# A change to a kernel

A Trainium2 kernel in raw Bass. Each change is traced through the code before it is run; then its result is given, and at the end why.

## The kernel

This version passes the check below.

~~~python
import concourse.bass as bass
from concourse import mybir
from contextlib import ExitStack
def build_deep_fm(nc, dense, sparse, table, w1x, w2t, b2c, fwc, wlx, out):
    fp32 = mybir.dt.float32
    i32 = mybir.dt.int32
    ALU = mybir.AluOpType
    ACT = mybir.ActivationFunctionType
    AX = mybir.AxisListType
    P = 128
    B, DS = dense.shape
    F = sparse.shape[1]
    CATS = table.shape[0] // F
    W = table.shape[1]
    E = W - 1
    H1 = w1x.shape[1]
    H2 = w2t.shape[1]
    HC = H1 // P
    TILES = B // P
    X = w1x.shape[0]
    LAG = 4
    ctx = ExitStack()
    with ctx:
        def sb(name, shape, dt=fp32):
            return ctx.enter_context(nc.sbuf_tensor(name, shape, dt))
        def pb(name, shape):
            return ctx.enter_context(nc.psum_tensor(name, shape, fp32))
        def sem(name):
            return ctx.enter_context(nc.semaphore(name))
        idx_raw = sb("idx_raw", [P, TILES * F], i32)
        idx_low = sb("idx_low", [P, TILES * F], i32)
        idx_wrap = sb("idx_wrap", [P, TILES * F], i32)
        idx_clip = sb("idx_clip", [P, TILES * F], i32)
        field_base = sb("field_base", [P, TILES, F], i32)
        row_idx = sb("row_idx", [P, TILES * F], i32)
        idx_now = [sb(f"idx_now{k}", [P, F], i32) for k in range(LAG)]
        rows = [sb(f"rows{k}", [P, F * W]) for k in range(LAG)]
        squares = sb("squares", [P, LAG, F * E])
        sum_sq = sb("sum_sq", [P, LAG, E])
        sum_emb = sb("sum_emb", [P, LAG, W])
        half_sq = sb("half_sq", [P, LAG, E])
        dense_sb = sb("dense_sb", [P, TILES * DS])
        x = sb("x", [P, LAG, P])
        xT = sb("xT", [X, LAG, P])
        h1 = sb("h1", [P, LAG, HC * P])
        h2 = sb("h2", [P, LAG, P])
        y = sb("y", [P, TILES])
        ident = sb("ident", [P, P])
        w1_sb = sb("w1_sb", [X, H1])
        w2_sb = sb("w2_sb", [P, HC, H2])
        b2_sb = sb("b2_sb", [H2, 1])
        fw_sb = sb("fw_sb", [H2, 1])
        wl_sb = sb("wl_sb", [X, 1])
        xT_ps = [pb(f"xT_ps{i}", [P, P]) for i in range(2)]
        h1_ps = [pb(f"h1_ps{i}", [P, HC * P]) for i in range(2)]
        h2_ps = [pb(f"h2_ps{i}", [H2, P]) for i in range(2)]
        y_ps = [pb(f"y_ps{i}", [P, 1]) for i in range(2)]
        idx_in = sem("idx_in")
        dense_in = sem("dense_in")
        weights_in = sem("weights_in")
        base_made = sem("base_made")
        ident_made = sem("ident_made")
        idx_step = sem("idx_step")
        idx_set = sem("idx_set")
        gathered = [sem(f"gathered{k}") for k in range(LAG)]
        squared = sem("squared")
        reduced = sem("reduced")
        x_fixed = sem("x_fixed")
        pooled_half = sem("pooled_half")
        x_made = sem("x_made")
        xT_done = sem("xT_done")
        xT_copied = sem("xT_copied")
        h1_done = sem("h1_done")
        h1_made = sem("h1_made")
        h2_done = sem("h2_done")
        h2_made = sem("h2_made")
        y_done = sem("y_done")
        y_made = sem("y_made")
        stored = sem("stored")
        block = ctx.enter_context(nc.Block())
        @block.sync
        def _(sp):
            sp.dma_start(idx_raw[:, :], sparse.rearrange("(p t) f -> p (t f)", p=P)).then_inc(idx_in, 16)
            sp.dma_start(dense_sb[:, :], dense.rearrange("(p t) d -> p (t d)", p=P)).then_inc(dense_in, 16)
            sp.dma_start(w1_sb[:, :], w1x).then_inc(weights_in, 16)
            sp.dma_start(w2_sb[:, :, :], w2t.rearrange("(c p) n -> p c n", p=P)).then_inc(weights_in, 16)
            sp.dma_start(b2_sb[:, :], b2c).then_inc(weights_in, 16)
            sp.dma_start(fw_sb[:, :], fwc).then_inc(weights_in, 16)
            sp.dma_start(wl_sb[:, :], wlx).then_inc(weights_in, 16)
            sp.wait_ge(y_made, TILES)
            sp.dma_start(out.rearrange("(p t) o -> p (t o)", p=P), y[:, :]).then_inc(stored, 16)
            sp.wait_ge(stored, 16)
        @block.gpsimd
        def _(pool):
            pool.iota(field_base[:, :, :], pattern=[[0, TILES], [CATS, F]], base=0,
                      channel_multiplier=0).then_inc(base_made, 1)
            pool.memset(ident[:, :], 0.0).then_inc(ident_made, 1)
            pool.wait_ge(ident_made, 1)
            pool.affine_select(out=ident[:, :], in_=ident[:, :], compare_op=ALU.not_equal, fill=1.0,
                               base=0, pattern=[[-1, P]], channel_multiplier=1).then_inc(ident_made, 1)
            with pool.Fori(0, TILES // LAG) as g:
                for k in range(LAG):
                    pool.wait_ge(idx_set, g * LAG + (k + 1))
                    pool.nop(nofuse=True)
                    for f in range(F):
                        pool.indirect_dma_start(
                            out=rows[k][:, f * W:(f + 1) * W], out_offset=None,
                            in_=table[:, :],
                            in_offset=bass.IndirectOffsetOnAxis(ap=idx_now[k][:, f:f + 1], axis=0),
                        ).then_inc(gathered[k], 16)
        @block.vector
        def _(dve):
            dve.wait_ge(idx_in, 16)
            nc.vector.tensor_scalar(idx_low[:, :], idx_raw[:, :], CATS - 1, None, ALU.min).then_inc(idx_step, 1)
            dve.wait_ge(idx_step, 1)
            nc.vector.tensor_scalar(idx_wrap[:, :], idx_low[:, :], 0, CATS, ALU.is_lt, ALU.mult).then_inc(idx_step, 1)
            dve.wait_ge(idx_step, 2)
            nc.vector.tensor_tensor(idx_clip[:, :], idx_low[:, :], idx_wrap[:, :], ALU.add).then_inc(idx_step, 1)
            dve.wait_ge(idx_step, 3)
            dve.wait_ge(base_made, 1)
            nc.vector.scalar_tensor_tensor(
                row_idx[:, :], idx_clip[:, :], 0, field_base[:, :, :].rearrange("p t f -> p (t f)"),
                ALU.max, ALU.add).then_inc(idx_step, 1)
            dve.wait_ge(idx_step, 4)
            for k in range(LAG):
                nc.vector.tensor_copy(idx_now[k][:, :], row_idx[:, k * F:(k + 1) * F]).then_inc(idx_set, 1)
            dve.wait_ge(dense_in, 16)
            nc.vector.memset(x[:, :, :], 1.0).then_inc(x_fixed, 1)
            def tile(g, k, set_next=True):
                t = g * LAG + k
                dve.wait_ge(gathered[k], (g + 1) * (16 * F))
                nc.vector.tensor_reduce(
                    sum_emb[:, k, :], rows[k][:, :].rearrange("p (f w) -> p w f", w=W),
                    AX.X, ALU.add).then_inc(reduced, 1)
                dve.wait_ge(squared, t + 1)
                nc.vector.tensor_reduce(
                    sum_sq[:, k, :], squares[:, k, :].rearrange("p (f e) -> p e f", e=E),
                    AX.X, ALU.add).then_inc(reduced, 1)
                dve.wait_ge(reduced, 2 * t + 2)
                if set_next:
                    nc.vector.tensor_copy(idx_now[k][:, :],
                                          row_idx[:, bass.ds((t + LAG) * F, F)]).then_inc(idx_set, 1)
                nc.vector.tensor_copy(x[:, k, E:W], sum_emb[:, k, E:W])
                nc.vector.tensor_copy(x[:, k, W:W + DS], dense_sb[:, bass.ds(t * DS, DS)])
                nc.vector.scalar_tensor_tensor(half_sq[:, k, :], sum_emb[:, k, 0:E], 0.5, sum_emb[:, k, 0:E],
                                               ALU.mult, ALU.mult).then_inc(pooled_half, 1)
                dve.wait_ge(pooled_half, t + 1)
                nc.vector.scalar_tensor_tensor(x[:, k, 0:E], sum_sq[:, k, :], -0.5, half_sq[:, k, :],
                                               ALU.mult, ALU.add).then_inc(x_made, 1)
                dve.wait_ge(xT_done, t + 1)
                nc.vector.tensor_copy(xT[:, k, :], xT_ps[k % 2][0:X, :]).then_inc(xT_copied, 1)
            with dve.Fori(0, TILES // LAG - 1) as g:
                for k in range(LAG):
                    tile(g, k)
            for k in range(LAG):
                tile(TILES // LAG - 1, k, set_next=False)
        @block.scalar
        def _(act):
            act.wait_ge(weights_in, 16 * 5)
            def tile(g, k):
                t = g * LAG + k
                act.wait_ge(gathered[k], (g + 1) * (16 * F))
                nc.scalar.activation(
                    squares[:, k, :].rearrange("p (f e) -> p f e", e=E),
                    rows[k][:, :].rearrange("p (f w) -> p f w", w=W)[:, :, 0:E],
                    ACT.Square).then_inc(squared, 1)
                act.wait_ge(h1_done, t + 1)
                nc.scalar.activation(h1[:, k, :], h1_ps[k % 2][:, :], ACT.Relu).then_inc(h1_made, 1)
                act.wait_ge(h2_done, t + 1)
                nc.scalar.activation(h2[:, k, :], h2_ps[k % 2][:, :], ACT.Relu, bias=b2_sb[:, 0:1]).then_inc(h2_made, 1)
                act.wait_ge(y_done, t + 1)
                nc.scalar.activation(y[:, bass.ds(t, 1)], y_ps[k % 2][:, :], ACT.Sigmoid).then_inc(y_made, 1)
            with act.Fori(0, TILES // LAG) as g:
                for k in range(LAG):
                    tile(g, k)
        @block.tensor
        def _(pe):
            pe.wait_ge(ident_made, 2)
            pe.wait_ge(weights_in, 16 * 5)
            def tile(g, k):
                t = g * LAG + k
                pe.wait_ge(x_fixed, 1)
                pe.wait_ge(x_made, t + 1)
                nc.tensor.transpose(xT_ps[k % 2][:, :], x[:, k, :], ident[:, :]).then_inc(xT_done, 1)
                pe.wait_ge(xT_copied, t + 1)
                for c in range(HC):
                    last = nc.tensor.matmul(h1_ps[k % 2][:, c * P:(c + 1) * P], w1_sb[:, c * P:(c + 1) * P],
                                            xT[:, k, :], start=True, stop=True)
                last.then_inc(h1_done, 1)
                pe.wait_ge(h1_made, t + 1)
                for c in range(HC):
                    last = nc.tensor.matmul(h2_ps[k % 2][:, :], w2_sb[:, c, :], h1[:, k, c * P:(c + 1) * P],
                                            start=(c == 0), stop=(c == HC - 1))
                last.then_inc(h2_done, 1)
                nc.tensor.matmul(y_ps[k % 2][:, :], xT[:, k, :], wl_sb[:, :], start=True, stop=False)
                pe.wait_ge(h2_made, t + 1)
                nc.tensor.matmul(y_ps[k % 2][:, :], h2[:, k, :], fw_sb[:, :], start=False, stop=True).then_inc(y_done, 1)
            with pe.Fori(0, TILES // LAG) as g:
                for k in range(LAG):
                    tile(g, k)
def kernel(r_ds_input, r_sp_input, L0_rec_emb_tables, L0_rec_lin_tables, L0_rec_lin_w, L0_rec_lin_b,
           L0_rec_w1, L0_rec_b1, L0_rec_w2, L0_rec_b2, L0_rec_fw, L0_rec_fb):
    import numpy as np
    import concourse.bacc as bacc
    from concourse.bass_utils import run_bass_kernel_spmd
    ds, sp, emb, lin, lin_w, lin_b, w1, b1, w2, b2, fw, fb = (np.asarray(a) for a in (
        r_ds_input, r_sp_input, L0_rec_emb_tables, L0_rec_lin_tables, L0_rec_lin_w, L0_rec_lin_b,
        L0_rec_w1, L0_rec_b1, L0_rec_w2, L0_rec_b2, L0_rec_fw, L0_rec_fb))
    F, C, E = emb.shape
    H1, H2 = w1.shape[0], w2.shape[0]
    zero = np.zeros((1, H1), w1.dtype)
    one = np.ones((1, 1), w1.dtype)
    arrays = {
        "dense": ds,
        "sparse": sp,
        "table": np.concatenate([emb, lin], axis=2).reshape(F * C, E + 1),
        "w1x": np.concatenate([w1.T[:E], zero, w1.T[E:], b1.reshape(1, H1), zero], axis=0),
        "w2t": np.ascontiguousarray(w2.T),
        "b2c": b2.reshape(H2, 1),
        "fwc": fw.reshape(H2, 1),
        "wlx": np.concatenate([zero.reshape(H1, 1)[:E], one, lin_w.T, lin_b.reshape(1, 1), fb.reshape(1, 1)], axis=0),
    }
    nc = bacc.Bacc("TRN2", target_bir_lowering=False, num_devices=1)
    aps = [nc.dram_tensor(n, a.shape, mybir.dt.from_np(a.dtype), kind="ExternalInput").ap()
           for n, a in arrays.items()]
    out = nc.dram_tensor("out", (ds.shape[0], 1), mybir.dt.float32, kind="ExternalOutput").ap()
    build_deep_fm(nc, *aps, out)
    return run_bass_kernel_spmd(nc, [arrays], core_ids=[0]).results[0]["out"]
~~~

## The check

Each version is built for the chip and then run in the instruction-level simulator with its race detector on. The run must end, and the outputs must be finite and agree with the reference within bounds. A version can fail by a data race, a semaphore race, a deadlock, NaN or inf, wrong values, a read of memory that it has not written, or a refusal by the build. The simulator fills memory that was never written with NaN and refuses most reads of bytes that still belong to an earlier tile.

## Change 1, to the kernel above

~~~diff
--- before.py
+++ after.py
@@ -1,8 +1,9 @@
 import concourse.bass as bass
 from concourse import mybir
 from contextlib import ExitStack
-def build_deep_fm(nc, dense, sparse, table, w1x, w2t, b2c, fwc, wlx, out):
+def build_deep_fm(nc, dense, sparse, cols, table, tabs, w1x, w2t, b2c, fwc, wlx, out):
     fp32 = mybir.dt.float32
+    bf16 = mybir.dt.bfloat16
     i32 = mybir.dt.int32
     ALU = mybir.AluOpType
     ACT = mybir.ActivationFunctionType
@@ -18,55 +19,129 @@
     HC = H1 // P
     TILES = B // P
     X = w1x.shape[0]
-    LAG = 4
+    MMF = tabs.shape[0]
+    GF = F - MMF
+    TW = tabs.shape[2]
+    J = P // E
+    HIS = TW // W
+    CHUNKS = HIS // J
+    TB = 4
+    BLOCKS = TILES // TB
+    N = TB * P
+    LO_BITS = 7
+    J_BITS = 2
+    GROUP = 5
+    GROUPS = CHUNKS // GROUP
+    SUB, HI = range(2)
+    assert J == 1 << J_BITS and P == 1 << LO_BITS and CHUNKS % GROUP == 0 and MMF == 4
+    codes_dram = nc.dram_tensor("codes_dram", (2, MMF * TILES, P), bf16).ap()
     ctx = ExitStack()
     with ctx:
         def sb(name, shape, dt=fp32):
             return ctx.enter_context(nc.sbuf_tensor(name, shape, dt))
-        def pb(name, shape):
-            return ctx.enter_context(nc.psum_tensor(name, shape, fp32))
+        def pb(name, shape, dt=fp32):
+            return ctx.enter_context(nc.psum_tensor(name, shape, dt))
         def sem(name):
             return ctx.enter_context(nc.semaphore(name))
         idx_raw = sb("idx_raw", [P, TILES * F], i32)
         idx_low = sb("idx_low", [P, TILES * F], i32)
         idx_wrap = sb("idx_wrap", [P, TILES * F], i32)
-        idx_clip = sb("idx_clip", [P, TILES * F], i32)
         field_base = sb("field_base", [P, TILES, F], i32)
         row_idx = sb("row_idx", [P, TILES * F], i32)
-        idx_now = [sb(f"idx_now{k}", [P, F], i32) for k in range(LAG)]
-        rows = [sb(f"rows{k}", [P, F * W]) for k in range(LAG)]
-        squares = sb("squares", [P, LAG, F * E])
-        sum_sq = sb("sum_sq", [P, LAG, E])
-        sum_emb = sb("sum_emb", [P, LAG, W])
-        half_sq = sb("half_sq", [P, LAG, E])
+        idx_now = [sb(f"idx_now{k}", [P, GF], i32) for k in range(TB)]
+        rows = [sb(f"rows{k}", [P, GF * W]) for k in range(TB)]
+        squares = sb("squares", [P, GF * E])
+        g_sum = sb("g_sum", [P, TB, W])
+        g_sq = sb("g_sq", [P, TB, E])
+        CR = MMF * TILES
+        col_raw = sb("col_raw", [CR, P], i32)
+        col_low = sb("col_low", [CR, P], i32)
+        col_wrap = sb("col_wrap", [CR, P], i32)
+        col_clip = sb("col_clip", [CR, P], i32)
+        col_bits = sb("col_bits", [CR, 2, P], i32)
+        col_code = sb("col_code", [CR, 2, P], bf16)
+        codes = [sb(f"codes{n}", [P, 2, N], bf16) for n in range(MMF)]
+        mm_clip = sb("mm_clip", [P, MMF, TILES], i32)
+        lo_i = sb("lo_i", [P, MMF * TILES], i32)
+        chunk_i = sb("chunk_i", [P, MMF * TILES], i32)
+        lo_of = sb("lo_of", [P, MMF * TILES])
+        chunk_of = sb("chunk_of", [P, MMF * TILES])
+        column_i = sb("column_i", [P, P], i32)
+        column = sb("column", [P, P], bf16)
+        ident_bf = sb("ident_bf", [P, P], bf16)
+        whereT = sb("whereT", [P, 2, N], bf16)
+        part_i = sb("part_i", [P, 1], i32)
+        sub_i = sb("sub_i", [P, 1], i32)
+        part_id = sb("part_id", [P, 1])
+        sub_id = sb("sub_id", [P, 1])
+        stage = [sb(f"stage{k}", [P, TW]) for k in range(2)]
+        part = [[sb(f"part{s}_{n}", [P, TW], bf16) for n in range(MMF)] for s in range(3)]
+        gates = sb("gates", [P, CHUNKS + 1, N], bf16)
+        picked_emb = sb("picked_emb", [P, N])
+        picked_lin = sb("picked_lin", [HIS, N])
+        picked_sq = sb("picked_sq", [P, N])
+        emb_acc = sb("emb_acc", [P, N])
+        lin_acc = sb("lin_acc", [HIS, N])
+        sq_acc = sb("sq_acc", [P, N])
         dense_sb = sb("dense_sb", [P, TILES * DS])
-        x = sb("x", [P, LAG, P])
-        xT = sb("xT", [X, LAG, P])
-        h1 = sb("h1", [P, LAG, HC * P])
-        h2 = sb("h2", [P, LAG, P])
+        sum_all = sb("sum_all", [P, TB, W])
+        sq_all = sb("sq_all", [P, TB, E])
+        half_sq = sb("half_sq", [P, TB, E])
+        x = sb("x", [P, TB, P])
+        xT = sb("xT", [X, N])
+        h1 = sb("h1", [P, HC, N])
+        h2 = sb("h2", [P, N])
         y = sb("y", [P, TILES])
         ident = sb("ident", [P, P])
+        fold = sb("fold", [P, E])
+        ones = sb("ones", [P, 1])
         w1_sb = sb("w1_sb", [X, H1])
         w2_sb = sb("w2_sb", [P, HC, H2])
         b2_sb = sb("b2_sb", [H2, 1])
         fw_sb = sb("fw_sb", [H2, 1])
         wl_sb = sb("wl_sb", [X, 1])
-        xT_ps = [pb(f"xT_ps{i}", [P, P]) for i in range(2)]
-        h1_ps = [pb(f"h1_ps{i}", [P, HC * P]) for i in range(2)]
-        h2_ps = [pb(f"h2_ps{i}", [H2, P]) for i in range(2)]
-        y_ps = [pb(f"y_ps{i}", [P, 1]) for i in range(2)]
+        cand = [pb(f"cand{k}", [P, N]) for k in range(2)]
+        lin_cand = pb("lin_cand", [P, N])
+        where = pb("where", [P, 2, N], bf16)
+        small_ps = pb("small_ps", [P, N])
+        xh_ps = pb("xh_ps", [P, N])
+        h1_ps = [pb(f"h1_ps{c}", [P, N]) for c in range(HC)]
+        sum_ps = small_ps[:, 0:TB * W].rearrange("p (i w) -> p i w", w=W)
+        sq_ps = small_ps[:, TB * W:TB * (W + E)].rearrange("p (i e) -> p i e", e=E)
+        y_ps = small_ps[:, TB * (W + E):TB * (W + E + 1)]
         idx_in = sem("idx_in")
+        cols_in = sem("cols_in")
         dense_in = sem("dense_in")
         weights_in = sem("weights_in")
+        stage_in = [sem(f"stage_in{k}") for k in range(2)]
+        codes_out = sem("codes_out")
+        codes_in = [sem(f"codes_in{n}") for n in range(MMF)]
         base_made = sem("base_made")
         ident_made = sem("ident_made")
         idx_step = sem("idx_step")
+        col_step = sem("col_step")
+        id_step = sem("id_step")
         idx_set = sem("idx_set")
-        gathered = [sem(f"gathered{k}") for k in range(LAG)]
+        consts_made = sem("consts_made")
+        part0_made = sem("part0_made")
+        rest1_made = sem("rest1_made")
+        part1_made = sem("part1_made")
+        part2_made = sem("part2_made")
+        gathered = [sem(f"gathered{k}") for k in range(TB)]
         squared = sem("squared")
         reduced = sem("reduced")
-        x_fixed = sem("x_fixed")
-        pooled_half = sem("pooled_half")
+        mm_step = sem("mm_step")
+        whereT_made = sem("whereT_made")
+        where_made = sem("where_made")
+        gates_made = sem("gates_made")
+        gates_free = sem("gates_free")
+        emb_picked = sem("emb_picked")
+        cand_free = sem("cand_free")
+        picked_squared = sem("picked_squared")
+        summed = sem("summed")
+        folded = sem("folded")
+        totals = sem("totals")
+        half_made = sem("half_made")
         x_made = sem("x_made")
         xT_done = sem("xT_done")
         xT_copied = sem("xT_copied")
@@ -81,28 +156,43 @@
         @block.sync
         def _(sp):
             sp.dma_start(idx_raw[:, :], sparse.rearrange("(p t) f -> p (t f)", p=P)).then_inc(idx_in, 16)
+            sp.dma_start(col_raw[:, :], cols).then_inc(cols_in, 16)
             sp.dma_start(dense_sb[:, :], dense.rearrange("(p t) d -> p (t d)", p=P)).then_inc(dense_in, 16)
+            sp.wait_ge(col_step, 8)
+            sp.dma_start(codes_dram.rearrange("q r p -> r q p"), col_code[:, :, :]).then_inc(codes_out, 16)
+            sp.wait_ge(codes_out, 16)
+            def load_codes(b, n):
+                src = codes_dram[:, bass.ds(b * TB + n * TILES, TB), :].rearrange("q t p -> q (t p)")
+                sp.dma_start(codes[n][:, :, :], src.unsqueeze(0).broadcast_to([P, 2, N])).then_inc(codes_in[n], 16)
+            for n in range(MMF):
+                load_codes(0, n)
             sp.dma_start(w1_sb[:, :], w1x).then_inc(weights_in, 16)
             sp.dma_start(w2_sb[:, :, :], w2t.rearrange("(c p) n -> p c n", p=P)).then_inc(weights_in, 16)
             sp.dma_start(b2_sb[:, :], b2c).then_inc(weights_in, 16)
             sp.dma_start(fw_sb[:, :], fwc).then_inc(weights_in, 16)
             sp.dma_start(wl_sb[:, :], wlx).then_inc(weights_in, 16)
-            sp.wait_ge(y_made, TILES)
+            with sp.Fori(1, BLOCKS) as b:
+                for n in range(MMF):
+                    sp.wait_ge(cand_free, b * MMF + (n - MMF + 3))
+                    load_codes(b, n)
+            sp.wait_ge(y_made, BLOCKS)
             sp.dma_start(out.rearrange("(p t) o -> p (t o)", p=P), y[:, :]).then_inc(stored, 16)
             sp.wait_ge(stored, 16)
         @block.gpsimd
         def _(pool):
             pool.iota(field_base[:, :, :], pattern=[[0, TILES], [CATS, F]], base=0,
                       channel_multiplier=0).then_inc(base_made, 1)
+            pool.iota(part_i[:, :], pattern=[[0, 1]], base=0, channel_multiplier=1).then_inc(base_made, 1)
+            pool.iota(column_i[:, :], pattern=[[1, P]], base=0, channel_multiplier=0).then_inc(base_made, 1)
             pool.memset(ident[:, :], 0.0).then_inc(ident_made, 1)
             pool.wait_ge(ident_made, 1)
             pool.affine_select(out=ident[:, :], in_=ident[:, :], compare_op=ALU.not_equal, fill=1.0,
                                base=0, pattern=[[-1, P]], channel_multiplier=1).then_inc(ident_made, 1)
-            with pool.Fori(0, TILES // LAG) as g:
-                for k in range(LAG):
-                    pool.wait_ge(idx_set, g * LAG + (k + 1))
+            with pool.Fori(0, BLOCKS) as b:
+                for k in range(TB):
+                    pool.wait_ge(idx_set, b * TB + (k + 1))
                     pool.nop(nofuse=True)
-                    for f in range(F):
+                    for f in range(GF):
                         pool.indirect_dma_start(
                             out=rows[k][:, f * W:(f + 1) * W], out_offset=None,
                             in_=table[:, :],
@@ -115,89 +205,277 @@
             dve.wait_ge(idx_step, 1)
             nc.vector.tensor_scalar(idx_wrap[:, :], idx_low[:, :], 0, CATS, ALU.is_lt, ALU.mult).then_inc(idx_step, 1)
             dve.wait_ge(idx_step, 2)
-            nc.vector.tensor_tensor(idx_clip[:, :], idx_low[:, :], idx_wrap[:, :], ALU.add).then_inc(idx_step, 1)
+            nc.vector.tensor_tensor(idx_wrap[:, :], idx_low[:, :], idx_wrap[:, :], ALU.add).then_inc(idx_step, 1)
             dve.wait_ge(idx_step, 3)
-            dve.wait_ge(base_made, 1)
+            dve.wait_ge(base_made, 3)
             nc.vector.scalar_tensor_tensor(
-                row_idx[:, :], idx_clip[:, :], 0, field_base[:, :, :].rearrange("p t f -> p (t f)"),
+                row_idx[:, :], idx_wrap[:, :], 0, field_base[:, :, :].rearrange("p t f -> p (t f)"),
                 ALU.max, ALU.add).then_inc(idx_step, 1)
             dve.wait_ge(idx_step, 4)
-            for k in range(LAG):
-                nc.vector.tensor_copy(idx_now[k][:, :], row_idx[:, k * F:(k + 1) * F]).then_inc(idx_set, 1)
-            dve.wait_ge(dense_in, 16)
-            nc.vector.memset(x[:, :, :], 1.0).then_inc(x_fixed, 1)
-            def tile(g, k, set_next=True):
-                t = g * LAG + k
-                dve.wait_ge(gathered[k], (g + 1) * (16 * F))
+            for k in range(TB):
+                nc.vector.tensor_copy(idx_now[k][:, :], row_idx[:, k * F + MMF:(k + 1) * F]).then_inc(idx_set, 1)
+            dve.wait_ge(cols_in, 16)
+            nc.vector.tensor_scalar(col_low[:, :], col_raw[:, :], CATS - 1, None, ALU.min).then_inc(col_step, 1)
+            dve.wait_ge(col_step, 1)
+            nc.vector.tensor_scalar(col_wrap[:, :], col_low[:, :], 0, CATS, ALU.is_lt, ALU.mult).then_inc(col_step, 1)
+            dve.wait_ge(col_step, 2)
+            nc.vector.tensor_tensor(col_wrap[:, :], col_low[:, :], col_wrap[:, :], ALU.add).then_inc(col_step, 1)
+            dve.wait_ge(col_step, 3)
+            nc.vector.tensor_scalar(col_clip[:, :], col_wrap[:, :], 0, None, ALU.max).then_inc(col_step, 1)
+            dve.wait_ge(col_step, 4)
+            nc.vector.tensor_scalar(col_bits[:, SUB, :], col_clip[:, :], LO_BITS, J - 1,
+                                    ALU.arith_shift_right, ALU.bitwise_and).then_inc(col_step, 1)
+            nc.vector.tensor_scalar(col_bits[:, HI, :], col_clip[:, :], LO_BITS, None,
+                                    ALU.arith_shift_right).then_inc(col_step, 1)
+            dve.wait_ge(col_step, 6)
+            for q in (SUB, HI):
+                nc.vector.tensor_copy(col_code[:, q, :], col_bits[:, q, :]).then_inc(col_step, 1)
+            nc.vector.tensor_scalar(mm_clip[:, :, :], idx_wrap[:, :].rearrange("p (t f) -> p f t", f=F)[:, 0:MMF, :],
+                                    0, None, ALU.max).then_inc(mm_step, 1)
+            dve.wait_ge(mm_step, 1)
+            mm_flat = mm_clip[:, :, :].rearrange("p n t -> p (n t)")
+            nc.vector.tensor_scalar(lo_i[:, :], mm_flat, P - 1, None, ALU.bitwise_and).then_inc(mm_step, 1)
+            nc.vector.tensor_scalar(chunk_i[:, :], mm_flat, LO_BITS + J_BITS, None,
+                                    ALU.arith_shift_right).then_inc(mm_step, 1)
+            dve.wait_ge(mm_step, 3)
+            nc.vector.tensor_copy(lo_of[:, :], lo_i[:, :]).then_inc(mm_step, 1)
+            nc.vector.tensor_scalar(chunk_of[:, :], chunk_i[:, :], 1, None, ALU.add).then_inc(mm_step, 1)
+            nc.vector.tensor_copy(column[:, :], column_i[:, :]).then_inc(mm_step, 1)
+            dve.wait_ge(ident_made, 2)
+            nc.vector.tensor_copy(ident_bf[:, :], ident[:, :]).then_inc(consts_made, 1)
+            nc.vector.tensor_scalar(sub_i[:, :], part_i[:, :], E.bit_length() - 1, None,
+                                    ALU.arith_shift_right).then_inc(id_step, 1)
+            nc.vector.tensor_copy(part_id[:, :], part_i[:, :]).then_inc(consts_made, 1)
+            dve.wait_ge(id_step, 1)
+            nc.vector.tensor_copy(sub_id[:, :], sub_i[:, :]).then_inc(consts_made, 1)
+            nc.vector.tensor_reduce(fold[:, :], ident[:, :].rearrange("p (j e) -> p e j", j=J), AX.X,
+                                    ALU.add).then_inc(consts_made, 1)
+            nc.vector.memset(ones[:, :], 1.0).then_inc(consts_made, 1)
+            nc.vector.memset(x[:, :, :], 1.0).then_inc(consts_made, 1)
+            nc.vector.memset(picked_sq[:, 0:1], 0.0).then_inc(cand_free, 2)
+            nc.vector.memset(picked_sq[:, 1:2], 0.0).then_inc(gates_free, GROUPS)
+            def rest1(n):
+                dve.wait_ge(part0_made, n + 1)
+                nc.vector.tensor_tensor(stage[n % 2][:, :], stage[n % 2][:, :], part[0][n][:, :],
+                                        ALU.subtract).then_inc(rest1_made, 1)
+            def rest2(n):
+                dve.wait_ge(part1_made, n + 1)
+                nc.vector.tensor_tensor(part[2][n][:, :], stage[n % 2][:, :], part[1][n][:, :],
+                                        ALU.subtract).then_inc(part2_made, 1)
+            def make_whereT(b, n):
+                for i in range(TB):
+                    at = bass.ds(b * TB + (n * TILES + i), 1)
+                    last = nc.vector.tensor_scalar(whereT[:, n % 2, i * P:(i + 1) * P], column[:, :],
+                                                   lo_of[:, at], chunk_of[:, at], ALU.is_equal, ALU.mult)
+                last.then_inc(whereT_made, 1)
+            def make_gates(b, n):
+                j = b * MMF + n
+                dve.wait_ge(where_made, j + 1)
+                for g in range(GROUPS):
+                    dve.wait_ge(gates_free, j * GROUPS + (g + 1))
+                    for c in range(g * GROUP, (g + 1) * GROUP):
+                        last = nc.vector.tensor_scalar(gates[:, c, :], where[:, n % 2, :], float(c + 1), None,
+                                                       ALU.is_equal)
+                    if g == GROUPS - 1:
+                        last = nc.vector.tensor_scalar(gates[:, CHUNKS, :], where[:, n % 2, :], 0.0, None, ALU.is_gt)
+                    last.then_inc(gates_made, 1)
+            ADDS = 3 * (MMF - 1)
+            def pick(b, n):
+                j = b * MMF + n
+                dve.wait_ge(gates_free, (j + 2) * GROUPS)
+                dve.wait_ge(codes_in[n], (b + 1) * 16)
+                emb, lin = (emb_acc, lin_acc) if n == 0 else (picked_emb, picked_lin)
+                nc.vector.scalar_tensor_tensor(emb[:, :], codes[n][:, SUB, :], sub_id[:, 0:1], cand[n % 2][:, :],
+                                               ALU.is_equal, ALU.mult).then_inc(emb_picked, 1)
+                nc.vector.scalar_tensor_tensor(lin[:, :], codes[n][0:HIS, HI, :], part_id[0:HIS, 0:1],
+                                               lin_cand[0:HIS, :], ALU.is_equal, ALU.mult).then_inc(cand_free, 1)
+                if n > 0:
+                    dve.wait_ge(emb_picked, j + 1)
+                    if n == 1:
+                        dve.wait_ge(picked_squared, j)
+                    else:
+                        dve.wait_ge(summed, b * ADDS + 3 * (n - 1))
+                    nc.vector.tensor_tensor(emb_acc[:, :], emb_acc[:, :], picked_emb[:, :],
+                                            ALU.add).then_inc(summed, 1)
+                    dve.wait_ge(cand_free, j + 3)
+                    nc.vector.tensor_tensor(lin_acc[:, :], lin_acc[:, :], picked_lin[:, :],
+                                            ALU.add).then_inc(summed, 1)
+            def add_squares(b, n):
+                if n > 0:
+                    dve.wait_ge(picked_squared, b * MMF + (n + 1))
+                    nc.vector.tensor_tensor(sq_acc[:, :], sq_acc[:, :], picked_sq[:, :],
+                                            ALU.add).then_inc(summed, 1)
+            def sum_tile(b, k, set_next):
+                t = b * TB + k
+                dve.wait_ge(gathered[k], (b + 1) * (16 * GF))
                 nc.vector.tensor_reduce(
-                    sum_emb[:, k, :], rows[k][:, :].rearrange("p (f w) -> p w f", w=W),
+                    g_sum[:, k, :], rows[k][:, :].rearrange("p (f w) -> p w f", w=W),
                     AX.X, ALU.add).then_inc(reduced, 1)
                 dve.wait_ge(squared, t + 1)
                 nc.vector.tensor_reduce(
-                    sum_sq[:, k, :], squares[:, k, :].rearrange("p (f e) -> p e f", e=E),
+                    g_sq[:, k, :], squares[:, :].rearrange("p (f e) -> p e f", e=E),
                     AX.X, ALU.add).then_inc(reduced, 1)
-                dve.wait_ge(reduced, 2 * t + 2)
                 if set_next:
+                    dve.wait_ge(reduced, 2 * t + 2)
                     nc.vector.tensor_copy(idx_now[k][:, :],
-                                          row_idx[:, bass.ds((t + LAG) * F, F)]).then_inc(idx_set, 1)
-                nc.vector.tensor_copy(x[:, k, E:W], sum_emb[:, k, E:W])
-                nc.vector.tensor_copy(x[:, k, W:W + DS], dense_sb[:, bass.ds(t * DS, DS)])
-                nc.vector.scalar_tensor_tensor(half_sq[:, k, :], sum_emb[:, k, 0:E], 0.5, sum_emb[:, k, 0:E],
-                                               ALU.mult, ALU.mult).then_inc(pooled_half, 1)
-                dve.wait_ge(pooled_half, t + 1)
-                nc.vector.scalar_tensor_tensor(x[:, k, 0:E], sum_sq[:, k, :], -0.5, half_sq[:, k, :],
+                                          row_idx[:, bass.ds((t + TB) * F + MMF, GF)]).then_inc(idx_set, 1)
+            def pool_block(b):
+                dve.wait_ge(folded, b + 1)
+                dve.wait_ge(reduced, (b + 1) * (2 * TB))
+                nc.vector.tensor_tensor(sum_all[:, :, :], g_sum[:, :, :], sum_ps, ALU.add).then_inc(totals, 1)
+                nc.vector.tensor_tensor(sq_all[:, :, :], g_sq[:, :, :], sq_ps, ALU.add).then_inc(totals, 1)
+                dve.wait_ge(totals, 2 * b + 2)
+                nc.vector.scalar_tensor_tensor(half_sq[:, :, :], sum_all[:, :, 0:E], 0.5, sum_all[:, :, 0:E],
+                                               ALU.mult, ALU.mult).then_inc(half_made, 1)
+                nc.vector.tensor_copy(x[:, :, E:W], sum_all[:, :, E:W])
+                nc.vector.tensor_copy(x[:, :, W:W + DS], dense_sb[:, bass.ds(b * (TB * DS), TB * DS)]
+                                      .rearrange("p (i d) -> p i d", d=DS))
+                dve.wait_ge(half_made, b + 1)
+                nc.vector.scalar_tensor_tensor(x[:, :, 0:E], sq_all[:, :, :], -0.5, half_sq[:, :, :],
                                                ALU.mult, ALU.add).then_inc(x_made, 1)
-                dve.wait_ge(xT_done, t + 1)
-                nc.vector.tensor_copy(xT[:, k, :], xT_ps[k % 2][0:X, :]).then_inc(xT_copied, 1)
-            with dve.Fori(0, TILES // LAG - 1) as g:
-                for k in range(LAG):
-                    tile(g, k)
-            for k in range(LAG):
-                tile(TILES // LAG - 1, k, set_next=False)
+                dve.wait_ge(xT_done, b + 1)
+                nc.vector.tensor_copy(xT[:, :], xh_ps[0:X, :]).then_inc(xT_copied, 1)
+            dve.wait_ge(mm_step, 6)
+            for n in (0, 1):
+                make_whereT(0, n)
+            for n in (0, 1):
+                rest1(n)
+            for n in (0, 1):
+                rest2(n)
+            make_gates(0, 0)
+            for n in (2, 3):
+                rest1(n)
+            for n in (2, 3):
+                rest2(n)
+            dve.wait_ge(dense_in, 16)
+            def body(b, last):
+                for n in range(MMF):
+                    if n + 2 < MMF:
+                        make_whereT(b, n + 2)
+                    elif not last:
+                        make_whereT(b + 1, n + 2 - MMF)
+                    if n + 1 < MMF:
+                        make_gates(b, n + 1)
+                    elif not last:
+                        make_gates(b + 1, 0)
+                    pick(b, n)
+                    sum_tile(b, n, not last)
+                    add_squares(b, n)
+                pool_block(b)
+            with dve.Fori(0, BLOCKS - 1) as b:
+                body(b, False)
+            body(BLOCKS - 1, True)
         @block.scalar
         def _(act):
+            def load_table(n):
+                act.dma_start(stage[n % 2][:, :], tabs[n, :, :]).then_inc(stage_in[n % 2], 16)
+            def part0(n):
+                act.wait_ge(stage_in[n % 2], 16 * (n // 2 + 1))
+                nc.scalar.copy(part[0][n][:, :], stage[n % 2][:, :]).then_inc(part0_made, 1)
+            def part1(n):
+                act.wait_ge(rest1_made, n + 1)
+                nc.scalar.copy(part[1][n][:, :], stage[n % 2][:, :]).then_inc(part1_made, 1)
+            for n in (0, 1):
+                load_table(n)
+            for n in (0, 1):
+                part0(n)
+            for n in (0, 1):
+                part1(n)
+            for n in (2, 3):
+                act.wait_ge(part2_made, n - 1)
+                load_table(n)
+            for n in (2, 3):
+                part0(n)
+            for n in (2, 3):
+                part1(n)
             act.wait_ge(weights_in, 16 * 5)
-            def tile(g, k):
-                t = g * LAG + k
-                act.wait_ge(gathered[k], (g + 1) * (16 * F))
-                nc.scalar.activation(
-                    squares[:, k, :].rearrange("p (f e) -> p f e", e=E),
-                    rows[k][:, :].rearrange("p (f w) -> p f w", w=W)[:, :, 0:E],
-                    ACT.Square).then_inc(squared, 1)
-                act.wait_ge(h1_done, t + 1)
-                nc.scalar.activation(h1[:, k, :], h1_ps[k % 2][:, :], ACT.Relu).then_inc(h1_made, 1)
-                act.wait_ge(h2_done, t + 1)
-                nc.scalar.activation(h2[:, k, :], h2_ps[k % 2][:, :], ACT.Relu, bias=b2_sb[:, 0:1]).then_inc(h2_made, 1)
-                act.wait_ge(y_done, t + 1)
-                nc.scalar.activation(y[:, bass.ds(t, 1)], y_ps[k % 2][:, :], ACT.Sigmoid).then_inc(y_made, 1)
-            with act.Fori(0, TILES // LAG) as g:
-                for k in range(LAG):
-                    tile(g, k)
+            with act.Fori(0, BLOCKS) as b:
+                for n in range(MMF):
+                    act.wait_ge(emb_picked, b * MMF + (n + 1))
+                    src, dst = (emb_acc, sq_acc) if n == 0 else (picked_emb, picked_sq)
+                    nc.scalar.activation(dst[:, :], src[:, :], ACT.Square).then_inc(picked_squared, 1)
+                    act.wait_ge(gathered[n], (b + 1) * (16 * GF))
+                    nc.scalar.activation(
+                        squares[:, :].rearrange("p (f e) -> p f e", e=E),
+                        rows[n][:, :].rearrange("p (f w) -> p f w", w=W)[:, :, 0:E],
+                        ACT.Square).then_inc(squared, 1)
+                for c in range(HC):
+                    act.wait_ge(h1_done, b * HC + (c + 1))
+                    nc.scalar.activation(h1[:, c, :], h1_ps[c][:, :], ACT.Relu).then_inc(h1_made, 1)
+                act.wait_ge(h2_done, b + 1)
+                nc.scalar.activation(h2[:, :], xh_ps[:, :], ACT.Relu, bias=b2_sb[:, 0:1]).then_inc(h2_made, 1)
+                act.wait_ge(y_done, b + 1)
+                nc.scalar.activation(y[:, bass.ds(b * TB, TB)], y_ps, ACT.Sigmoid).then_inc(y_made, 1)
         @block.tensor
         def _(pe):
+            def turn_where(b, n):
+                pe.wait_ge(whereT_made, b * MMF + (n + 1))
+                for i in range(TB):
+                    last = nc.tensor.transpose(where[:, n % 2, i * P:(i + 1) * P],
+                                               whereT[:, n % 2, i * P:(i + 1) * P], ident_bf[:, :])
+                last.then_inc(where_made, 1)
+            def look_up(b, n, last_field=False):
+                j = b * MMF + n
+                pe.wait_ge(cand_free, j + 1)
+                for g in range(GROUPS):
+                    pe.wait_ge(gates_made, j * GROUPS + (g + 1))
+                    for c in range(g * GROUP, (g + 1) * GROUP):
+                        for s in range(3):
+                            last = nc.tensor.matmul(cand[n % 2][:, :], part[s][n][:, c * P:(c + 1) * P],
+                                                    gates[:, c, :], start=(c == 0 and s == 0),
+                                                    stop=(c == CHUNKS - 1 and s == 2))
+                    if g < GROUPS - 1:
+                        last.then_inc(gates_free, 1)
+                    if g == 0 and not last_field:
+                        turn_where(b + (n + 1) // MMF, (n + 1) % MMF)
+                pe.wait_ge(cand_free, j + 2)
+                for s in range(3):
+                    last = nc.tensor.matmul(lin_cand[0:HIS, :], part[s][n][:, CHUNKS * P:CHUNKS * P + HIS],
+                                            gates[:, CHUNKS, :], start=(s == 0), stop=(s == 2))
+                last.then_inc(gates_free, 1)
+            def mlp(b):
+                pe.wait_ge(summed, (b + 1) * (3 * (MMF - 1)))
+                for i in range(TB):
+                    t = slice(i * P, (i + 1) * P)
+                    nc.tensor.matmul(sum_ps[:, i, 0:E], emb_acc[:, t], fold[:, :], start=True, stop=True)
+                    nc.tensor.matmul(sum_ps[:, i, E:W], lin_acc[:, t], ones[0:HIS, :], start=True, stop=True)
+                    last = nc.tensor.matmul(sq_ps[:, i, :], sq_acc[:, t], fold[:, :], start=True, stop=True)
+                last.then_inc(folded, 1)
+                pe.wait_ge(x_made, b + 1)
+                for i in range(TB):
+                    last = nc.tensor.transpose(xh_ps[:, i * P:(i + 1) * P], x[:, i, :], ident[:, :])
+                last.then_inc(xT_done, 1)
+                pe.wait_ge(xT_copied, b + 1)
+                for c in range(HC):
+                    nc.tensor.matmul(h1_ps[c][:, :], w1_sb[:, c * P:(c + 1) * P], xT[:, :],
+                                     start=True, stop=True).then_inc(h1_done, 1)
+                for c in range(HC):
+                    pe.wait_ge(h1_made, b * HC + (c + 1))
+                    last = nc.tensor.matmul(xh_ps[:, :], w2_sb[:, c, :], h1[:, c, :],
+                                            start=(c == 0), stop=(c == HC - 1))
+                last.then_inc(h2_done, 1)
+                pe.wait_ge(h2_made, b + 1)
+                for i in range(TB):
+                    t = slice(i * P, (i + 1) * P)
+                    nc.tensor.matmul(y_ps[:, i:i + 1], xT[:, t], wl_sb[:, :], start=True, stop=False)
+                    last = nc.tensor.matmul(y_ps[:, i:i + 1], h2[:, t], fw_sb[:, :], start=False, stop=True)
+                last.then_inc(y_done, 1)
+            pe.wait_ge(consts_made, 1)
+            turn_where(0, 0)
+            pe.wait_ge(part2_made, 2)
+            look_up(0, 0)
             pe.wait_ge(ident_made, 2)
             pe.wait_ge(weights_in, 16 * 5)
-            def tile(g, k):
-                t = g * LAG + k
-                pe.wait_ge(x_fixed, 1)
-                pe.wait_ge(x_made, t + 1)
-                nc.tensor.transpose(xT_ps[k % 2][:, :], x[:, k, :], ident[:, :]).then_inc(xT_done, 1)
-                pe.wait_ge(xT_copied, t + 1)
-                for c in range(HC):
-                    last = nc.tensor.matmul(h1_ps[k % 2][:, c * P:(c + 1) * P], w1_sb[:, c * P:(c + 1) * P],
-                                            xT[:, k, :], start=True, stop=True)
-                last.then_inc(h1_done, 1)
-                pe.wait_ge(h1_made, t + 1)
-                for c in range(HC):
-                    last = nc.tensor.matmul(h2_ps[k % 2][:, :], w2_sb[:, c, :], h1[:, k, c * P:(c + 1) * P],
-                                            start=(c == 0), stop=(c == HC - 1))
-                last.then_inc(h2_done, 1)
-                nc.tensor.matmul(y_ps[k % 2][:, :], xT[:, k, :], wl_sb[:, :], start=True, stop=False)
-                pe.wait_ge(h2_made, t + 1)
-                nc.tensor.matmul(y_ps[k % 2][:, :], h2[:, k, :], fw_sb[:, :], start=False, stop=True).then_inc(y_done, 1)
-            with pe.Fori(0, TILES // LAG) as g:
-                for k in range(LAG):
-                    tile(g, k)
+            pe.wait_ge(consts_made, 6)
+            pe.wait_ge(part2_made, MMF)
+            with pe.Fori(0, BLOCKS - 1) as b:
+                for n in range(1, MMF):
+                    look_up(b, n)
+                look_up(b + 1, 0)
+                mlp(b)
+            for n in range(1, MMF):
+                look_up(BLOCKS - 1, n, last_field=(n == MMF - 1))
+            mlp(BLOCKS - 1)
 def kernel(r_ds_input, r_sp_input, L0_rec_emb_tables, L0_rec_lin_tables, L0_rec_lin_w, L0_rec_lin_b,
            L0_rec_w1, L0_rec_b1, L0_rec_w2, L0_rec_b2, L0_rec_fw, L0_rec_fb):
     import numpy as np
@@ -206,14 +484,22 @@
     ds, sp, emb, lin, lin_w, lin_b, w1, b1, w2, b2, fw, fb = (np.asarray(a) for a in (
         r_ds_input, r_sp_input, L0_rec_emb_tables, L0_rec_lin_tables, L0_rec_lin_w, L0_rec_lin_b,
         L0_rec_w1, L0_rec_b1, L0_rec_w2, L0_rec_b2, L0_rec_fw, L0_rec_fb))
+    B = sp.shape[0]
     F, C, E = emb.shape
     H1, H2 = w1.shape[0], w2.shape[0]
+    P, M = 128, 4
+    HIS = -(-C // (4 * P)) * 4
     zero = np.zeros((1, H1), w1.dtype)
     one = np.ones((1, 1), w1.dtype)
+    def by_lo(a):
+        a = np.concatenate([a, np.zeros((M, HIS * P - C, a.shape[2]), a.dtype)], axis=1)
+        return a.reshape(M, HIS, P, a.shape[2]).transpose(0, 2, 1, 3).reshape(M, P, HIS * a.shape[2])
     arrays = {
         "dense": ds,
         "sparse": sp,
+        "cols": np.ascontiguousarray(sp[:, :M].reshape(P, B // P, M).transpose(2, 1, 0)).reshape(M * (B // P), P),
         "table": np.concatenate([emb, lin], axis=2).reshape(F * C, E + 1),
+        "tabs": np.concatenate([by_lo(emb[:M]), by_lo(lin[:M])], axis=2),
         "w1x": np.concatenate([w1.T[:E], zero, w1.T[E:], b1.reshape(1, H1), zero], axis=0),
         "w2t": np.ascontiguousarray(w2.T),
         "b2c": b2.reshape(H2, 1),
~~~

### Trace

1. Hunks in the diff's order.
   - Signature and constants: `cols`, `tabs`, `bf16`, TB = 4, N = 512, GROUP = 5, and DRAM scratch `codes_dram`.
   - Buffers: `col_*`, `codes`, `whereT`, `stage`, `part`, `gates`, `picked_*`, `*_acc`. PSUM: `cand` x2, `lin_cand`, `where`, `small_ps`, `xh_ps`, `h1_ps` x HC.
   - Semaphores: `cand_free`, `gates_free`, `gates_made`, `where_made`, `whereT_made`, `summed` and others.
   - Sync: `codes_dram` round trip and per-block `load_codes`.
   - GpSimd: two more iotas, and gathers cut to GF fields.
   - Vector: index codes, table splits, gates, picks, `pool_block`.
   - Scalar: table loads and splits, squares, MLP activations.
   - Tensor: `turn_where`, `look_up`, `mlp`.
   - Host: `cols`, `tabs`.

2. Shapes and layout. J = 4 makes E = 32 and W = 33. B, F, C and H1 are not printed. If C gave HIS = 80, then CHUNKS = 20, GROUPS = 4 and TW = 2640; those numbers illustrate the rest. `by_lo` puts row `hi*128+lo` at partition lo, column `hi*E+e`. Chunk is index>>9, sub is (index>>7)&3 and hi is index>>7. `LO_BITS + J_BITS`, `J - 1` and the HI code match that. Column order `n*TILES+t` in `cols` agrees with `bass.ds(b * TB + n * TILES, TB)`. Values look right.

3. PSUM space. Each of `cand0`, `cand1`, `lin_cand`, `small_ps` and `xh_ps` is 512*4 = 2048 bytes, one bank. `where` is `[P, 2, N]` in bf16: 2*512*2 = 2048 bytes, so both halves sit in one bank. With HC = 2 the total is exactly 8 banks. The SBUF total cannot be formed without TILES and F. The largest terms are `part` at 12*5280 = 63360 bytes, `gates` at 21504 and `stage` at 21120, so nothing printed shows an overflow.

4. Operands. bf16 transposes write bf16 PSUM, and each run is 128 elements on a 4-byte boundary, which the Trainium skill's PSUM page permits for pairs. Each `pick` instruction has one PSUM tensor input plus codes from SBUF. Both additions in `pool_block` have one PSUM input. GpSimd touches no PSUM. Increments of 2 and GROUPS on the two `picked_sq` memsets are unusual; no printed line shows a refusal.

5. Codes through DRAM. Do the loads see the stores? SP waits for `col_step` 8 (4 + 2 + 2 increments), stores, then waits for `codes_out` 16. Reloading `codes[n]` for block b waits for `cand_free` b*4+n-1; `pick(b-1,n)` raises it to 2+(4(b-1)+n+1) = 4b+n-1. Equal, so closed.

6. Stage splits. ACT loads 0 and 1, `part0` copies, `rest1` subtracts in place after `part0_made`, `part1` follows `rest1_made`, and `rest2` follows `part1_made`. Loading table 2 waits for `part2_made` 1 and table 3 for 2. Closed.

7. Gates and cand counts. `gates_free` starts at 4. Field j=0 needs 1..4. Field j=1 needs 5..8, and `look_up(0,0)` gives 3 from groups plus 1 after the linear matmul. The DVE increment precedes every PE one, since PE first waits for `gates_made`. `cand_free` starts at 2; `look_up` j needs j+1, meaning `pick(j-2)` has run, and the linear matmul needs j+2. In the last block `last_field` skips the turn and DVE makes no further `whereT`. Could the block edge deadlock? `look_up(b+1,0)` needs gates made before `pick(b,3)`, and its linear matmul needs that pick, which needs nothing of PE later than `look_up(b,3)`. No cycle.

8. Accumulators. At n=1 `dve.wait_ge(picked_squared, j)` covers ACT's read of `emb_acc`; at n=2 `summed` must reach 9b+3, the emb, lin and square additions of n=1. Overwriting accumulators in block b+1 follows `folded` b+1. `squares` is single: ACT's next write waits for `emb_picked`, issued after the previous reduce on DVE's FIFO queue. `small_ps` holds three regions: block b+1's folds wait for `summed`, which depends on ACT squares issued after the sigmoid of b. Closed.

9. `whereT` and `where` by bytes. `make_whereT(b,n+2)` follows `make_gates(b,n)`, which waited for `where_made`. `turn_where` of j+1 writes half (j+1)%2, last read by `make_gates(j-1)`, finished before `gates_made` reaches 4j+1. No byte is raced.

10. Is the same access pair safe by bank? `look_up(0,0)` waits for `gates_made` 1, runs group 0, then at `if g == 0 and not last_field` calls `turn_where(0,1)`, whose only wait is `whereT_made` 2, already met because both `make_whereT` calls precede `make_gates(0,0)`. Its four transposes write `where[:, 1, ...]`.

11. Meanwhile DVE in `make_gates(0,0)` has incremented `gates_made` to 1 and goes on to g = 1, 2, 3. Their waits ask `gates_free` for 2, 3 and 4, all met by the initial 4. Fifteen comparisons plus the `is_gt` still read `where[:, 0, :]`. Nothing orders those reads with the PE transposes. The halves are bytes 0-1023 and 1024-2047 of one bank on the same partitions.

12. The PSUM page of the Trainium skill states that TensorE writing and VectorE reading one bank and quadrant at once collide even at disjoint columns, and asks for semaphore guarding by bank. A middle field repeats it: for j=5 PE turns field 6 after `gates_made` 21, while DVE still has groups 1 to 3 of field 5 to read.

13. Other PSUM pairs. `cand[n%2]` is read by `pick` while PE writes the other `cand` bank. `lin_cand` is guarded by `cand_free` j+2. `xh_ps` passes through `xT_copied` and `h2_made`. Only `where` shares a bank between concurrent engines.

14. Weighing. Counts, lifetimes and values hold as traced. The unordered PE write and DVE read in the bank of `where` arise from the first field onward on the semaphore graph, independent of timing. The forecast is a race of the bank-conflict kind; the remaining doubt is whether overlap in disjoint bytes of the bank is reported.

Verdict before the run: it fails with a data race (chance of passing: 36 in 100).

### Result

The version failed with a data race.

~~~text
PsumBankConflict: PSUM bank conflict (core 0): PE WRITE(where) and the earlier DVE READ(where) both use PSUM bank 3, partitions 0-31, and nothing orders them: the earlier instruction is DVE instruction #60 and engine PE is only synchronized with DVE instructions through #48.
Prior Instruction I-501 : DVE TensorScalarPtr out=[dt.bfloat16@gates_set+8192:[[13312, 128], [1, 512]]] in=[dt.bfloat16@where_set:[[1024, 128], [1, 512]], 17] op0=AluOpType.is_equal reverse0=False op1=AluOpType.bypass reverse1=False apply_transpose=False is_tensor_scalar_addr=False is_scalar_tensor_tensor=False is_tensor_tensor_scan=False negate_second_output=False 
Current Instruction I-1289 :  PE Matmult wait:S[whereT_made]>=2 out=[dt.bfloat16@where_set+512:[[1024, 128], [1, 128]]] in=[dt.bfloat16@ident_bf_set:[[128, 128], [1, 128]], dt.bfloat16@whereT_set+512:[[1024, 128], [1, 128]]] start_tensor_calc=True stop_tensor_calc=True is_transpose=True tile_size=(128, 128) tile_position=(0, 0) 
~~~

## Trying a fix

Step 11 found it. I-1289 writes `where_set+512` after only `whereT_made` 2; I-501 (DVE #60) reads half 0 for c = 16, `gates_set+8192`. PE knows DVE through #48. The turn must follow all reads of field j, hence the last `gates_made` wait.

~~~diff
--- before.py
+++ after.py
@@ -427,5 +427,5 @@
                     if g < GROUPS - 1:
                         last.then_inc(gates_free, 1)
-                    if g == 0 and not last_field:
+                    if g == GROUPS - 1 and not last_field:
                         turn_where(b + (n + 1) // MMF, (n + 1) % MMF)
                 pe.wait_ge(cand_free, j + 2)
~~~

The last group waits for `gates_made` (j+1)*GROUPS, whose increment sits on the `is_gt`, the final DVE read of field j. The next reads wait for `where_made` j+2, so the bank alternates in order. No deadlock appears: `make_gates` of j needs nothing from the later turn, and `whereT_made` j+2 precedes it. Counts and PSUM space are unchanged. The main doubt is a second fault that this conflict hid. Chance of passing: 85 in 100.

The patched version failed with a data race.

~~~text
RaceCondition: Single-core race (core 0)
WRITE(picked_emb) without proper synchronization with prior op READ(picked_emb) which is DVE instruction #608, but this WRITE is only synchronized with DVE instructions through #607.
Prior Instruction I-1099 : DVE TensorTensor wait:S[picked_squared]>=13 out=[dt.float32@emb_acc_set:[[512, 128], [1, 512]]] in=[dt.float32@emb_acc_set:[[512, 128], [1, 512]], dt.float32@picked_emb_set:[[512, 128], [1, 512]]] op=AluOpType.add  update:S[summed]++1
[cut]
~~~

### A second try, on top of the first

The bank conflict is gone, and a second fault that it hid shows. I-1099 is the embedding addition of `pick`. Its wait for `picked_squared` 13 means b = 3, n = 1, so it lies in the last body. The message is cut before the writer, likely the `picked_emb` write of n = 2. The last DVE wait on its own work before that is `cand_free` j+3, on the linear pick, likely #607; `gates_free`, `squared` and `picked_squared` cover no later DVE instruction. In the loop, `reduced` 2*t+2 follows the addition and orders its read. The change moved that wait, once unconditional, under `if set_next`, so the last body lost it. Moving it back also covers `picked_lin`, and n = 3, in one place.

~~~diff
--- before.py
+++ after.py
@@ -316,6 +316,6 @@
                     g_sq[:, k, :], squares[:, :].rearrange("p (f e) -> p e f", e=E),
                     AX.X, ALU.add).then_inc(reduced, 1)
+                dve.wait_ge(reduced, 2 * t + 2)
                 if set_next:
-                    dve.wait_ge(reduced, 2 * t + 2)
                     nc.vector.tensor_copy(idx_now[k][:, :],
                                           row_idx[:, bass.ds((t + TB) * F + MMF, GF)]).then_inc(idx_set, 1)
~~~

Both `reduced` increments come from reductions issued before the wait, and for tile t they total 2*t+2, so it cannot deadlock. It follows both additions of `pick(b, n)` and precedes the picks of n+1, giving the last body the loop's ordering. No buffer or other count changes. The remaining risk is a further ordering that only the last body lacks, for instance in `pool_block`, or wrong values at the end. Chance of passing: 88 in 100.

The patched version passed the check.

The pass confirms both patches together, not run on a chip; the `reduced` hunk had no run of its own. They cure both races, giving up the overlap of the next field's turn with groups 1 to 4's comparisons. In try 1, "The turn must follow all reads of field j" is too strong: halves in separate banks would also serve, if PSUM had a free bank; with HC = 2, which step 3 assumes, all eight are taken. In try 2, the last body does not follow from the count of 13 alone, since `BLOCKS` is not printed; it follows from the `reduced` wait, which every loop body has after the addition and only the last body lacks. That the racing write is the one of n = 2 is inferred, since the message is cut.

## Why change 1 failed

The Trainium skill's PSUM page decides the first fault: a TensorE write and a VectorE read of one bank and quadrant collide, even at disjoint columns. Formerly `x_made` held each transpose behind DVE's previous `xT_ps` copy. A chip would be harmed whenever the accesses overlap: error status, wrong reads. Second, the check wants a wait that covers DVE's read, or an explicit drain, between that read and its later write of a buffer; the unconditional `reduced` wait gave that.

The trace in hindsight. Steps 3 and 10 to 12 decided the first fault. Step 8 closed the accumulators without asking what orders the rewrite of `picked_emb` after its addition in the last body, so step 14's "Counts, lifetimes and values hold as traced" went too far; the second run showed it.

Step 2 offers HIS = 80 as an illustration, and later counts rest on it. The printed row of 13312 = 26*512 gives CHUNKS = 25 and GROUPS = 5. So step 11's groups 1 to 3 and "Fifteen comparisons" become groups 1 to 4 and twenty; step 12's `gates_made` 21 becomes 26; step 9's 4j+1 becomes 5j+1; the starting credit is 5. The argument about the bank is unchanged.

The first result settles the doubt that step 14 left: disjoint bytes of one bank are reported. It also shows that the build accepted the increments questioned in step 4, and the patched version passed with them.

To carry over. When a PSUM tensor is double-buffered between any two of TensorE, VectorE and ScalarE, check that its halves occupy different banks or different 32-partition quadrants, or order the accesses by bank and quadrant; semaphores that order each half's bytes do not order accesses to a bank both halves share. When a wait moves under a condition, check what else it ordered where the condition is false.
